# Earlier second layer norm of batch 0: statistics, normalisation and transposes moved within work windows 4 and 5

A Trainium2 kernel in Tile, reviewed for correctness before it was run.

## The reference

~~~python
import numpy as np
import jax
import jax.numpy as jnp
def _softmax(x, axis=-1):
    return jax.nn.softmax(x, axis=axis)
def _gelu(x):
    return jax.nn.gelu(x, approximate=True)
def _silu(x):
    return jax.nn.silu(x)
def _sigmoid(x):
    return jax.nn.sigmoid(x)
def _layernorm(x, axis=-1, eps=1e-05):
    m = jnp.mean(x, axis=axis, keepdims=True)
    v = jnp.var(x, axis=axis, keepdims=True)
    return (x - m) / jnp.sqrt(v + eps)
def _scatter_add(tgt, idx, src, axis=0):
    return tgt.at[idx].add(src)
def _segment_sum(src, seg, n):
    return jax.ops.segment_sum(src, seg, n)
kernel_name = 'mk_xattn_seq_d1_seqx_r4_95ed9b'
def setup_inputs(seed: int=0):
    np.random.seed(seed)
    _w = jnp.asarray
    def _rec_inputs():
        import jax
        import jax.numpy as jnp
        _rk = jax.random.key(seed)
        x = 7.22e-05 + 1 * jax.random.normal(jax.random.fold_in(_rk, 1), (4, 512, 512), jnp.float32)
        _lenS = 512 - jax.random.randint(jax.random.fold_in(_rk, 7), (4,), 0, max(1, 512 // 4) + 1, jnp.int32)
        _lenS2 = 512 - jax.random.randint(jax.random.fold_in(_rk, 8), (4,), 0, max(1, 512 // 4) + 1, jnp.int32)
        _ctx_2048P = jax.random.normal(jax.random.fold_in(_rk, 11), (4, 16, 512), jnp.float32)
        _ctx_2048c = jax.random.dirichlet(jax.random.fold_in(_rk, 511), 0.3 * jnp.ones((16,), jnp.float32), (4, 512))
        _ctx_2048t = jnp.einsum('bsk,bkd->bsd', _ctx_2048c, _ctx_2048P)
        _ctx_2048t = _ctx_2048t * jax.lax.rsqrt(jnp.mean(jnp.square(_ctx_2048t)) + 1e-12) * 0.953939
        ctx_2048 = 2.81802e-05 + 1.00001 * (_ctx_2048t + 0.3 * jax.random.normal(jax.random.fold_in(_rk, 611), (4, 512, 512), jnp.float32))
        _validS = jnp.arange(512)[None, :] < _lenS[:, None]
        _validS2 = jnp.arange(512)[None, :] < _lenS2[:, None]
        _causal = jnp.tril(jnp.ones((512, 512), dtype=bool))
        mask_BxS2_bf1 = jnp.ones((4, 512), dtype=bool)
        return (x, ctx_2048, mask_BxS2_bf1)
    x, ctx_2048, mask_BxS2_bf1 = _rec_inputs()
    def _L0_xattn_setup():
        import jax, jax.numpy as jnp
        import numpy as np
        D = 512
        H = 16
        HD = D // H
        INNER = 4 * D
        EPS = 1e-05
        def layer_norm(x, w, b):
            mu = jnp.mean(x, axis=-1, keepdims=True)
            var = jnp.mean(jnp.square(x - mu), axis=-1, keepdims=True)
            return (x - mu) * jax.lax.rsqrt(var + EPS) * w + b
        key = jax.random.key(seed)
        ks = jax.random.split(key, 12)
        B, LQ, LK = (4, 256, 512)
        std = 0.02
        inp = {'hidden_states': jax.random.normal(ks[0], (B, LQ, D), jnp.float32), 'encoder_hidden_states': jax.random.normal(ks[1], (B, LK, D), jnp.float32), 'encoder_attention_mask': jnp.ones((B, LK), dtype=bool), 'ln1_w': jnp.ones((D,), jnp.float32), 'ln1_b': jnp.zeros((D,), jnp.float32), 'q_w': jax.random.normal(ks[2], (D, D), jnp.float32) * std, 'q_b': jnp.zeros((D,), jnp.float32), 'k_w': jax.random.normal(ks[3], (D, D), jnp.float32) * std, 'k_b': jnp.zeros((D,), jnp.float32), 'v_w': jax.random.normal(ks[4], (D, D), jnp.float32) * std, 'v_b': jnp.zeros((D,), jnp.float32), 'cproj_w': jax.random.normal(ks[5], (D, D), jnp.float32) * std, 'cproj_b': jnp.zeros((D,), jnp.float32), 'ln2_w': jnp.ones((D,), jnp.float32), 'ln2_b': jnp.zeros((D,), jnp.float32), 'fc_w': jax.random.normal(ks[6], (D, INNER), jnp.float32) * std, 'fc_b': jnp.zeros((INNER,), jnp.float32), 'proj_w': jax.random.normal(ks[7], (INNER, D), jnp.float32) * std, 'proj_b': jnp.zeros((D,), jnp.float32)}
        return inp
    _L0_xattn_all = _L0_xattn_setup()
    _L0_xattn_in = {k: v for k, v in _L0_xattn_all.items() if k in ('ln1_w', 'ln1_b', 'q_w', 'q_b', 'k_w', 'k_b', 'v_w', 'v_b', 'cproj_w', 'cproj_b', 'ln2_w', 'ln2_b', 'fc_w', 'fc_b', 'proj_w', 'proj_b')}
    del _L0_xattn_all
    return {'x': x, 'ctx_2048': ctx_2048, 'mask_BxS2_bf1': mask_BxS2_bf1, 'L0_xattn_ln1_w': _L0_xattn_in['ln1_w'], 'L0_xattn_ln1_b': _L0_xattn_in['ln1_b'], 'L0_xattn_q_w': _L0_xattn_in['q_w'], 'L0_xattn_q_b': _L0_xattn_in['q_b'], 'L0_xattn_k_w': _L0_xattn_in['k_w'], 'L0_xattn_k_b': _L0_xattn_in['k_b'], 'L0_xattn_v_w': _L0_xattn_in['v_w'], 'L0_xattn_v_b': _L0_xattn_in['v_b'], 'L0_xattn_cproj_w': _L0_xattn_in['cproj_w'], 'L0_xattn_cproj_b': _L0_xattn_in['cproj_b'], 'L0_xattn_ln2_w': _L0_xattn_in['ln2_w'], 'L0_xattn_ln2_b': _L0_xattn_in['ln2_b'], 'L0_xattn_fc_w': _L0_xattn_in['fc_w'], 'L0_xattn_fc_b': _L0_xattn_in['fc_b'], 'L0_xattn_proj_w': _L0_xattn_in['proj_w'], 'L0_xattn_proj_b': _L0_xattn_in['proj_b']}
def reference(x, ctx_2048, mask_BxS2_bf1, L0_xattn_ln1_w, L0_xattn_ln1_b, L0_xattn_q_w, L0_xattn_q_b, L0_xattn_k_w, L0_xattn_k_b, L0_xattn_v_w, L0_xattn_v_b, L0_xattn_cproj_w, L0_xattn_cproj_b, L0_xattn_ln2_w, L0_xattn_ln2_b, L0_xattn_fc_w, L0_xattn_fc_b, L0_xattn_proj_w, L0_xattn_proj_b):
    import jax
    import jax.numpy as jnp
    def _L0_xattn_ref(hidden_states, encoder_hidden_states, encoder_attention_mask, ln1_w, ln1_b, q_w, q_b, k_w, k_b, v_w, v_b, cproj_w, cproj_b, ln2_w, ln2_b, fc_w, fc_b, proj_w, proj_b):
        import jax, jax.numpy as jnp
        import numpy as np
        D = 512
        H = 16
        HD = D // H
        INNER = 4 * D
        EPS = 1e-05
        def layer_norm(x, w, b):
            mu = jnp.mean(x, axis=-1, keepdims=True)
            var = jnp.mean(jnp.square(x - mu), axis=-1, keepdims=True)
            return (x - mu) * jax.lax.rsqrt(var + EPS) * w + b
        B, LQ, _ = hidden_states.shape
        LK = encoder_hidden_states.shape[1]
        residual = hidden_states
        x = layer_norm(hidden_states, ln1_w, ln1_b)
        q = (x @ q_w + q_b).reshape(B, LQ, H, HD).transpose(0, 2, 1, 3)
        k = (encoder_hidden_states @ k_w + k_b).reshape(B, LK, H, HD).transpose(0, 2, 1, 3)
        v = (encoder_hidden_states @ v_w + v_b).reshape(B, LK, H, HD).transpose(0, 2, 1, 3)
        scale = 1.0 / np.sqrt(HD).astype(np.float32)
        scores = jnp.einsum('bhqd,bhkd->bhqk', q, k) * scale
        mask = encoder_attention_mask[:, None, None, :]
        mask_value = jnp.finfo(scores.dtype).min
        scores = jnp.where(mask, scores, mask_value)
        attn = jax.nn.softmax(scores, axis=-1)
        out = jnp.einsum('bhqk,bhkd->bhqd', attn, v)
        out = out.transpose(0, 2, 1, 3).reshape(B, LQ, D)
        out = out @ cproj_w + cproj_b
        hidden = out + residual
        residual = hidden
        y = layer_norm(hidden, ln2_w, ln2_b)
        y = jax.nn.gelu(y @ fc_w + fc_b, approximate=True)
        y = y @ proj_w + proj_b
        return residual + y
    x = _L0_xattn_ref(x, ctx_2048, mask_BxS2_bf1, L0_xattn_ln1_w, L0_xattn_ln1_b, L0_xattn_q_w, L0_xattn_q_b, L0_xattn_k_w, L0_xattn_k_b, L0_xattn_v_w, L0_xattn_v_b, L0_xattn_cproj_w, L0_xattn_cproj_b, L0_xattn_ln2_w, L0_xattn_ln2_b, L0_xattn_fc_w, L0_xattn_fc_b, L0_xattn_proj_w, L0_xattn_proj_b)
    return x
_drawn_inputs = setup_inputs
def setup_inputs(seed=0):
    import zlib
    import numpy as np
    out = dict(_drawn_inputs(seed))
    spreads = {'L0_xattn_ln1_w': (1.0, 0.6),
     'L0_xattn_ln1_b': (0.0, 0.8),
     'L0_xattn_q_b': (0.0, 0.8),
     'L0_xattn_k_b': (0.0, 0.8),
     'L0_xattn_v_b': (0.0, 0.1),
     'L0_xattn_cproj_b': (0.0, 0.1),
     'L0_xattn_ln2_w': (1.0, 0.2),
     'L0_xattn_ln2_b': (0.0, 0.342),
     'L0_xattn_fc_b': (0.0, 0.1),
     'L0_xattn_proj_b': (0.0, 0.1)}
    factors = {'L0_xattn_q_w': 7.391, 'L0_xattn_k_w': 7.323}
    for name, (base, spread) in spreads.items():
        noise = np.random.default_rng([zlib.crc32(name.encode()), seed]).standard_normal(out[name].shape)
        drawn = base * np.exp(spread * noise) if base else spread * noise
        out[name] = jnp.asarray(drawn.astype(out[name].dtype))
    for name, factor in factors.items():
        out[name] = (out[name] * factor).astype(out[name].dtype)
    return out
~~~

## The kernel before

This version passed the check below.

~~~python
from contextlib import ExitStack
import numpy as np
import concourse.bass as bass
import concourse.tile as tile
from concourse import mybir
from concourse.bass import ts
from concourse.masks import make_identity
from concourse._compat import with_exitstack
F32 = mybir.dt.float32
U8 = mybir.dt.uint8
AF = mybir.ActivationFunctionType
ALU = mybir.AluOpType
PSUM = bass.MemoryType.PSUM
FMAX = float(np.finfo(np.float32).max)
EPS = 1e-5
P = 128
B, L, D, H = 4, 512, 512, 16
HD = D // H
INNER = 4 * D
NT = L // P
ND = D // P
NG = ND
HG = H // NG
NF = INNER // P
NQ = 4
FQ = NF // NQ
NI = P // HD
NW = B * NG
AHEAD = 3
SPLIT = 1
FIRST = 2
LAG = 4
IN_G = (1, 3, 5, 7)
IN_XE = (25, 27, 29, 31)
AT = {u: (u - 5) // 2 for u in (5, 7, 9, 11, 13, 15, 17, 19, 53, 55, 57, 59, 61, 63)}
BY_ACT = ((1, 1), (1, 2))
NORM_ACT = BY_ACT + ((2, 0),)
MW = 8
WARM = 9
PW = 2 * NT * HG * HD
LN1W, LN1B, QB, KB, LN2W, LN2B, FCB = 0, 4, 8, 12, 16, 20, 24
NVEC = 24 + NF
@with_exitstack
def xattn_block(ctx: ExitStack, tc: tile.TileContext, x, encT, mask, q_w, k_w, v_w, c_w, fc_w, p_w, vecs, rows, out):
    nc = tc.nc
    scale = float(np.float32(1.0) / np.sqrt(HD).astype(np.float32))
    def pools(stack, **bufs):
        return [stack.enter_context(tc.tile_pool(name=n, bufs=k)) for n, k in bufs.items()]
    const, keep, hids, tiles, small = pools(ctx, const=1, keep=1, hids=6, tiles=4, small=4)
    dram = ctx.enter_context(tc.tile_pool(name="dram", bufs=1, space=bass.MemoryType.DRAM))
    ps_acc = ctx.enter_context(tc.tile_pool(name="ps_acc", bufs=4, space=PSUM))
    att = ctx.enter_context(ExitStack())
    one, two, five = pools(att, one=1, two=2, five=5)
    ps_sc = att.enter_context(tc.tile_pool(name="ps_sc", bufs=1, space=PSUM))
    ctx.enter_context(tc.manual_schedule())
    ident = const.tile([P, P], F32, tag="ident", name="ident")
    vec = const.tile([P, NVEC], F32, tag="vec", name="vec")
    row = const.tile([P, 3, D], F32, tag="row", name="row")
    m8 = one.tile([P, L], U8, tag="m8", name="m8")
    nhalf = const.tile([P, NT], F32, tag="nhalf", name="nhalf")
    qb = const.tile([P, NG], F32, tag="qb", name="qb")
    wc = one.tile([P, ND, D], F32, tag="wc", name="wc")
    xe = one.tile([P, NI * (PW + 2 * HD)], F32, tag="xe", name="xe")
    gt = const.tile([P, NI * (PW + 2 * HD)], F32, tag="gt", name="gt")
    eT, xT = (xe[:, i * ND * L : (i + 1) * ND * L].rearrange("p (d l) -> p d l", d=ND) for i in range(2))
    gT = [gt[:, i * FQ * L : (i + 1) * FQ * L].rearrange("p (k l) -> p k l", k=FQ) for i in range(2)]
    pbt = const.tile([P, NF * D], F32, tag="pbt", name="pbt")
    ptt = const.tile([P, 3 * (NF // 2) * (D // 2)], F32, tag="ptt", name="ptt")
    pb = pbt.rearrange("p (c i n) -> p c i n", c=NF // 2, i=2)
    pt = ptt.rearrange("p (s c n) -> p s c n", s=3, c=NF // 2)
    ys = const.tile([P, 3, 2, L // 2], F32, tag="ys", name="ys")
    wsum = const.tile([P, 2, 3, 2, P], F32, tag="wsum", name="wsum")
    def k_q(w, i):
        n = w % 4 * 2 + i
        return pbt[:, n * D : (n + 1) * D]
    def mlp_w(n):
        n = n % MW + MW
        return pbt[:, n * D : (n + 1) * D]
    def score_tile():
        n = count[2] % 6
        count[2] += 1
        n = n // 2 * 4 + n % 2
        return ptt[:, n * D : (n + 1) * D]
    def score_pair():
        n = (count[2] - 1) % 6 // 2 * 4
        return ptt[:, n * D : (n + 2) * D]
    def kqv_w(w, i):
        n = 4 * i + 2 + w % 2
        return ptt[:, n * D : (n + 1) * D].rearrange("p (d f) -> p d f", d=ND)
    S = {}
    count = [0, 0, 0, 0, 0]
    Q = [nc.sync]
    def acc_tile(name):
        return ps_acc.tile([P, D], F32, tag="acc", name=name)
    def ln_stat(key, t, src):
        if t == 0:
            S["mv", key] = small.tile([P, NT, 2], F32, tag="mv", name=f"mv{key[0]}_{key[1]}")
        st = small.tile([P, 6], F32, tag="st", name=f"st{key[0]}_{key[1]}_{t}")
        nc.vector.bn_stats(st, src)
        nc.vector.bn_aggr(S["mv", key][:, t, :], st)
    def ln_rs(key):
        ve = small.tile([P, NT], F32, tag="ve", name=f"ve{key[0]}_{key[1]}")
        nc.gpsimd.tensor_scalar(ve, S["mv", key][:, :, 1], EPS, 1.0, ALU.add, ALU.mult)
        rs = small.tile([P, NT], F32, tag="rs", name=f"rs{key[0]}_{key[1]}")
        nc.gpsimd.tensor_tensor(rs, ve, nhalf, ALU.pow)
        S["rs", key] = rs
        if key in NORM_ACT:
            nm = small.tile([P, NT], F32, tag="nm", name=f"nm{key[0]}_{key[1]}")
            nc.gpsimd.tensor_tensor(nm, S["mv", key][:, :, 0], rs, ALU.mult)
            nc.gpsimd.tensor_scalar(nm, nm, -1.0, 0.0, ALU.mult, ALU.add)
            S["nm", key] = nm
    def ln_norm(key, t, dst, src):
        if key in NORM_ACT:
            nc.scalar.activation(
                dst, src, AF.Identity, bias=S["nm", key][:, t : t + 1], scale=S["rs", key][:, t : t + 1]
            )
            return
        nc.vector.tensor_scalar(
            dst, src, S["mv", key][:, t, 0:1], S["rs", key][:, t : t + 1], ALU.subtract, ALU.mult
        )
    def ln_turn(key, d, xn, dst):
        w, bi = (LN1W, LN1B) if key[0] == 1 else (LN2W, LN2B)
        tp = acc_tile(f"tp{key[0]}_{key[1]}_{d}")
        for t in range(NT):
            nc.tensor.transpose(tp[:, ts(t, P)], xn[t][:, ts(d, P)], ident)
        wd, bd = vec[:, w + d : w + d + 1], vec[:, bi + d : bi + d + 1]
        if d in (1, 2) and key not in BY_ACT:
            nc.vector.tensor_scalar(dst[:, d, :], tp, wd, bd, ALU.mult, ALU.add)
        else:
            nc.scalar.activation(dst[:, d, :], tp, AF.Identity, bias=bd, scale=wd)
    def queue(b):
        return Q[0] if b else nc.sync
    def load_enc(b):
        for d in range(ND):
            queue(b).dma_start(out=eT[:, d, :], in_=encT[b, ts(d, P), :])
    def load_x(b):
        S["xn", b] = [tiles.tile([P, D], F32, tag="xn", name=f"xn1_{b}_{t}") for t in range(NT)]
        for t in range(NT):
            queue(b).dma_start(out=S["xn", b][t], in_=x[b, ts(t, P), :])
    def ln1(b, part):
        xn = S["xn", b]
        for t in range(NT):
            if part == 2:
                ln_norm((1, b), t, xn[t], xn[t])
            elif t // 2 == part:
                ln_stat((1, b), t, xn[t])
        if part == 1:
            ln_rs((1, b))
    def ln1_turn(b, d):
        ln_turn((1, b), d, S["xn", b], xT)
    def load_mask(b, queue):
        queue.dma_start(out=m8, in_=mask[b : b + 1, :].broadcast_to([P, L]))
    def make_mb(b):
        mb = one.tile([P, L], F32, tag="mb", name=f"mb_{b}")
        nc.vector.tensor_scalar(mb, m8, 0.0, FMAX, ALU.is_equal, ALU.mult)
        if b + 1 < B:
            load_mask(b + 1, nc.gpsimd)
        S["mb", b] = mb
    def load_w(w, queue=None, names=("wk", "wq", "wv")):
        if w >= NW:
            return
        g = w % NG
        for i, (n, src) in enumerate((("wk", k_w), ("wq", q_w), ("wv", v_w))):
            if n in names:
                S[n, w] = kqv_w(w, i)
                (queue or Q[0]).dma_start(out=S[n, w], in_=src[:, g, :, :])
    def prep_k(w):
        b, g = divmod(w, NG)
        kT = k_q(w, 0)
        acc = acc_tile(f"acck_{w}")
        for d in range(ND):
            nc.tensor.matmul(acc, S["wk", w][:, d, :], eT[:, d, :], start=(d == 0), stop=(d == ND - 1))
        load_w(w + 2, names=("wk",))
        nc.scalar.activation(kT, acc, AF.Identity, bias=vec[:, KB + g : KB + g + 1], scale=1.0)
        S["kT", w] = kT
    def prep_q(w):
        b, g = divmod(w, NG)
        qT = k_q(w, 1)
        acc = acc_tile(f"accq_{w}")
        for d in range(ND):
            nc.tensor.matmul(acc, S["wq", w][:, d, :], xT[:, d, :], start=(d == 0), stop=(d == ND - 1))
        load_w(w + 2, names=("wq",))
        nc.scalar.activation(qT, acc, AF.Identity, bias=qb[:, g : g + 1], scale=-scale)
        S["qT", w] = qT
    def prep_v(w):
        b = w // NG
        v = five.tile([P, NT, P], F32, tag="v", name=f"v_{w}")
        acc = acc_tile(f"accv_{w}")
        for t in range(NT):
            for d in range(ND):
                nc.tensor.matmul(
                    acc[:, ts(t, P)], eT[:, d, ts(t, P)], S["wv", w][:, d, :],
                    start=(d == 0), stop=(d == ND - 1),
                )
        load_w(w + 2, names=("wv",))
        nc.scalar.copy(v, acc.rearrange("p (t f) -> p t f", t=NT))
        S["v", w] = v
        if w:
            v_bias(w)
    def v_bias(w):
        v, bias = S["v", w], row[:, 2, ts(w % NG, P)]
        nc.gpsimd.tensor_tensor(v, v, bias[:, None, :].broadcast_to([P, NT, P]), ALU.add)
    def scores(w, qt):
        if qt == 0:
            S["sums", w] = small.tile([P, NT, HG], F32, tag="sums", name=f"sums_{w}")
        qT, kT, sums = S["qT", w], S["kT", w], S["sums", w]
        sc = ps_sc.tile([P, HG, L], F32, tag="sc", name=f"sc_{w}_{qt}")
        for h in range(HG):
            r = slice(h * HD, (h + 1) * HD)
            nc.tensor.matmul(sc[:, h, :], qT[r, ts(qt, P)], kT[r, :], start=True, stop=True)
        for h in range(HG):
            s = score_tile()
            mn = small.tile([P, 1], F32, tag="mn", name=f"mn_{w}_{qt}_{h}")
            nc.vector.tensor_tensor_reduce(
                out=s, in0=sc[:, h, :], in1=S["mb", w // NG], scale=1.0, scalar=FMAX,
                op0=ALU.add, op1=ALU.min, accum_out=mn,
            )
            nc.scalar.activation(s, s, AF.Exp, bias=mn, scale=-1.0, accum_out=sums[:, qt, h : h + 1])
            if h % 2:
                S["ps", w, qt, h // 2] = score_pair()
    def turn(w, qt):
        half, q = divmod(qt, 2)
        if q == 0:
            S["tb", w, half] = two.tile([P, NI, PW + 2 * HD], F32, tag="tb", name=f"tb_{w}_{half}")
        tb = S["tb", w, half]
        tv = tb[:, :, :PW].rearrange("p j (a t h q) -> p a h t j q", a=2, t=NT, h=HG)
        two_heads = [(tv[:, q, 2 * k : 2 * k + 2], S["ps", w, qt, k]) for k in range(HG // 2)]
        for k in range(HG // 2 - q):
            nc.vector.transpose(*two_heads[k])
        if q == 0:
            return
        rs = small.tile([P, 2, HG], F32, tag="rsum", name=f"rsum_{w}_{half}")
        nc.vector.reciprocal(rs, S["sums", w][:, 2 * half : 2 * half + 2, :])
        rr = one.tile([P, 2, HG, HD], F32, tag="rr", name=f"rr_{w}_{half}")
        nc.scalar.copy(rr, rs[:, :, :, None].broadcast_to([P, 2, HG, HD]))
        nc.vector.transpose(*two_heads[-1])
        nc.vector.transpose(
            tb[:, :, PW:].rearrange("p j (a q) -> p a j q", a=2), rr.rearrange("p a h d -> p (a h d)")
        )
        waiting.append((w, half))
        if w < NW - 1 or half == 0:
            exchange()
    waiting, held = [], []
    def exchange():
        while waiting:
            w, half = waiting[0]
            if 2 * w + half not in IN_G + IN_XE:
                if held:
                    return
                held.append((w, half))
            waiting.pop(0)
            copies(w, half)
    def copies(w, half):
        tb = S["tb", w, half]
        pair = 2 * w + half
        if pair in IN_G or pair in IN_XE:
            pT = (gt if pair in IN_G else xe).rearrange("p (i n) -> p i n", i=NI)
        else:
            pT = one.tile([P, NI, PW + 2 * HD], F32, tag="pT", name=f"pT_{w}_{half}")
        for d in range(NI):
            for i in (0, 2, 1, 3):
                j = (i + d) % NI
                q = nc.scalar if w == NW - 1 and half and i % 2 else nc.sync
                q.dma_start(out=pT[ts(j, HD), i], in_=tb[ts(i, HD), j])
        S["pT", w, half] = pT
    def attend(w, half):
        b, g = divmod(w, NG)
        if g == 0 and half == 0:
            S["oT", b] = one.tile([P, NG, L], F32, tag="oT", name=f"oT_{b}")
        v, pT = S["v", w], S["pT", w, half]
        av = acc_tile(f"av_{w}_{half}")
        o = S["oT", b][:, g, ts(half, 2 * P)]
        shape, kw = "p (a i q) -> p a i q", dict(a=2, i=NI)
        pv = pT[:, :, :PW].rearrange("p i (a t h q) -> p t h a i q", a=2, t=NT, h=HG)
        p = [[pv[:, t, h] for h in range(HG)] for t in range(NT)]
        r = pT[:, :, PW:].rearrange("p i (a q) -> p a i q", a=2)
        for t in range(NT):
            for h in range(HG):
                nc.tensor.matmul(
                    av[ts(h, HD), : 2 * P].rearrange(shape, **kw), v[:, t, ts(h, HD)], p[t][h],
                    start=(t == 0), stop=(t == NT - 1),
                )
        o, a = o.rearrange(shape, **kw), av[:, : 2 * P].rearrange(shape, **kw)
        nc.vector.tensor_tensor(o, a, r, ALU.mult)
        if (w, half) in held:
            held.remove((w, half))
        exchange()
    def add_row(h, i):
        nc.gpsimd.tensor_tensor(h, h, row[:, i, :], ALU.add)
    def stays(b, t):
        return b == 0 or b == SPLIT and t < 2
    def load_h(b, *ts_):
        if ("xa", b) not in S:
            S["xa", b] = dram.tile([L, D], F32, tag=f"xa{b}", name=f"xa{b}")
        for t in ts_:
            if b == B - 1:
                S["h", b, t] = k_q(t // 2, t % 2)
            else:
                pool, tag = (hids, "hid") if stays(b, t) else (tiles, "xn")
                S["h", b, t] = pool.tile([P, D], F32, tag=tag, name=f"h_{b}_{t}")
            Q[0].dma_start(out=S["h", b, t], in_=x[b, ts(t, P), :])
            if stays(b, t):
                S["hid", b, t] = S["h", b, t]
    def c_bias(b):
        for t in range(NT):
            add_row(S["h", b, t], 0)
    def cproj(b, t):
        h = S["h", b, t]
        acc = acc_tile(f"accc_{b}_{t}")
        for g in range(NG):
            nc.tensor.matmul(acc, S["oT", b][:, g, ts(t, P)], wc[:, g, :], start=(g == 0), stop=(g == NG - 1))
        nc.vector.tensor_tensor(h, acc, h, ALU.add)
        if not stays(b, t):
            (nc.sync if b == B - 1 else nc.gpsimd).dma_start(out=S["xa", b][ts(t, P), :], in_=h)
    def load_xn(b):
        for t in range(NT):
            S["h", b, t] = tiles.tile([P, D], F32, tag="xn", name=f"hn_{b}_{t}")
            Q[0].dma_start(out=S["h", b, t], in_=S["xa", b][ts(t, P), :])
    def load_hid(b, ts_):
        for t in ts_:
            if ("hid", b, t) not in S:
                S["hid", b, t] = hids.tile([P, D], F32, tag="hid", name=f"hid_{b}_{t}")
            Q[0].dma_start(out=S["hid", b, t], in_=S["xa", b][ts(t, P), :])
        for t in ts_:
            add_row(S["hid", b, t], 1)
    def stat2(b, t):
        ln_stat((2, b), t, S["h", b, t])
    def norm2(b, t):
        h = S["h", b, t]
        y = tiles.tile([P, D], F32, tag="xn", name=f"xn2_{b}_{t}") if stays(b, t) else h
        S.setdefault(("yn", b), {})[t] = y
        ln_norm((2, b), t, y, h)
    def proj_bias(b):
        for t in range(NT):
            if stays(b, t):
                add_row(S["hid", b, t], 1)
    def ln2_turn(b, d):
        if d == 0:
            S["yT", b] = keep.tile([P, ND, L], F32, tag="yT", name=f"yT_{b}")
        ln_turn((2, b), d, S["yn", b], S["yT", b])
    weights, products = [], []
    for b in range(SPLIT + 1):
        steps = [("fc", 0), ("fc", 1), ("p", 0), ("fc", 2), ("p", 1), ("fc", 3), ("p", 2), ("p", 3)]
        for name, q in steps if b < SPLIT else [(n, q) for n, q in steps if q < FIRST]:
            for k in range(FQ):
                last = len(products) + (k if name == "fc" else NT - 1)
                weights.append((name, b, q * FQ + k, last))
            products += [(name, b, q, k) for k in range(FQ)]
    weights += [("p", SPLIT, FIRST * FQ + k, None) for k in range(MW)]
    def load_mlp():
        while count[0] < len(weights) and (count[0] < MW or weights[count[0] - MW][3] < count[1]):
            name, b, f, _ = weights[count[0]]
            w = mlp_w(count[0])
            if name == "fc":
                w = w.rearrange("p (d f) -> p d f", d=ND)
            Q[0].dma_start(out=w, in_=fc_w[:, f, :, :] if name == "fc" else p_w[ts(f, P), :])
            S[name + "w", b, f] = w
            count[0] += 1
    NP = NF // 2
    HL = L // 2
    def sub(o, x0, x1, engine=None):
        (engine or nc.vector).tensor_tensor(o, x0, x1, ALU.subtract)
    def add(engine, o, x0, x1):
        engine.tensor_tensor(o, x0, x1, ALU.add)
    def a_sums(a11, a12, a21, a22, s1, s2, s3, s4, engine=None):
        add(engine or nc.vector, s1, a21, a22)
        sub(s3, a11, a21, engine)
        sub(s2, s1, a11, engine)
        sub(s4, a12, s2, engine)
    def b_sums(b11, b12, b21, b22, t1, t2, t3, t4):
        sub(t1, b12, b11)
        sub(t2, b22, t1)
        sub(t3, b22, b12)
        sub(t4, b21, t2)
    def y_blocks(b):
        return [S["yT", b][:, 2 * k : 2 * k + 2, j * HL : (j + 1) * HL] for k in range(2) for j in range(2)]
    def y_sums(b):
        y11, y12, y21, y22 = y_blocks(b)
        e = nc.vector if b else nc.gpsimd
        sub(ys[:, 0], y12, y11)
        sub(ys[:, 1], y22, ys[:, 0])
        sub(y12, y22, y12, e)
        sub(ys[:, 2], y21, ys[:, 1], e)
    def acc_half(name):
        return acc_tile(name).rearrange("p (i l) -> p i l", i=2)
    def fc_seven(b, c, g, a, s, half):
        y11, t3, y21, y22 = y_blocks(b)
        t1, t2, t4 = (ys[:, i] for i in range(3))
        s1, s2, s3, s4 = s
        q1, q26 = (acc_half(f"{n}_{b}_{c}") for n in ("q1", "q26"))
        q57, q34 = (half(f"{n}_{b}_{c}") for n in ("q57", "q34"))
        p1 = small.tile([P, HL], F32, tag="p1", bufs=1, name=f"p1_{b}_{c}")
        g = g.rearrange("p i (j l) -> p (i j) l", j=2)
        def product(o, x, y):
            for k in range(2):
                nc.tensor.matmul(o, x[:, k], y[:, k], start=(k == 0), stop=(k == 1))
        product(q1[:, 0], a[0][:, 0:2], y11)
        nc.scalar.copy(p1, q1[:, 0])
        product(q26[:, 0], a[0][:, 2:4], y21)
        product(q26[:, 1], s2, t2)
        add(nc.vector, g[:, 0:4:3], q26, p1[:, None, :].broadcast_to([P, 2, HL]))
        product(q57[:, 1], s3, t3)
        product(q57[:, 0], s1, t1)
        u2 = g[:, 3:4]
        add(nc.vector, g[:, 1:3], q57, u2.broadcast_to([P, 2, HL]))
        add(nc.vector, g[:, 3], q57[:, 0], g[:, 2])
        product(q34[:, 0], s4, y22)
        product(q34[:, 1], a[1][:, 2:4], t4)
        add(nc.vector, g[:, 1:3], q34, g[:, 1:3])
        for i in range(2):
            f = 2 * c + i
            h = g[:, 2 * i : 2 * i + 2]
            nc.scalar.activation(h, h, AF.Gelu_apprx_tanh, bias=vec[:, FCB + f : FCB + f + 1], scale=1.0)
    fc_pairs = [(b, c) for b in range(SPLIT) for c in range(NP)]
    def raw_pair(b, c):
        return [S["fcw", b, 2 * c + i] for i in range(2)]
    def fc_sums():
        while count[3] < len(fc_pairs) and count[3] < count[4] + 2:
            b, c = fc_pairs[count[3]]
            if ("fcw", b, 2 * c + 1) not in S:
                return
            x, y = raw_pair(b, c)
            s = wsum[:, count[3] % 2]
            a_sums(x[:, :2], x[:, 2:], y[:, :2], y[:, 2:], s[:, 0], s[:, 1], y[:, :2], s[:, 2], nc.gpsimd)
            S["ws", b, c] = s[:, 0], s[:, 1], y[:, :2], s[:, 2]
            count[3] += 1
    def fc(b, f):
        q, k = divmod(f, FQ)
        acc = acc_tile(f"accf_{b}_{f}")
        for d in range(ND):
            nc.tensor.matmul(acc, S["fcw", b, f][:, d, :], S["yT", b][:, d, :], start=(d == 0), stop=(d == ND - 1))
        nc.scalar.activation(
            gT[q % 2][:, k, :], acc, AF.Gelu_apprx_tanh, bias=vec[:, FCB + f : FCB + f + 1], scale=1.0
        )
        count[1] += 1
        load_mlp()
    def fc_by_pair(b, c):
        q, k = divmod(2 * c, FQ)
        fc_seven(b, c, gT[q % 2][:, k : k + 2, :], raw_pair(b, c), S["ws", b, c], acc_half)
        count[1] += 2
        count[4] += 1
        load_mlp()
        fc_sums()
    def proj(b, q, t):
        acc = acc_tile(f"accp_{b}_{q}_{t}")
        for k in range(FQ):
            nc.tensor.matmul(
                acc, gT[q % 2][:, k, ts(t, P)], S["pw", b, q * FQ + k], start=(k == 0), stop=(k == FQ - 1)
            )
        h = S["hid", b, t]
        nc.vector.tensor_tensor(h, acc, h, ALU.add)
        if q == NQ - 1:
            (nc.gpsimd if b == 0 else nc.sync).dma_start(out=out[b, ts(t, P), :], in_=h)
        count[1] += 1
        load_mlp()
        fc_sums()
    wa = [gt[:, i * 2048 : i * 2048 + 1024].rearrange("p (i d f) -> p i d f", i=2, d=ND) for i in range(2)]
    ws = [gt[:, i * 2048 + 1024 : i * 2048 + 2048].rearrange("p (i k f) -> p i k f", i=4, k=2) for i in range(2)]
    def load_wa(c):
        for i in range(2):
            nc.sync.dma_start(out=wa[c % 2][:, i], in_=fc_w[:, 2 * c + i, :, :])
    def sum_wa(c):
        a = wa[c % 2]
        a_sums(a[:, 0, :2], a[:, 0, 2:], a[:, 1, :2], a[:, 1, 2:], *(ws[c % 2][:, i] for i in range(4)))
    def p_sums(c):
        c = slice(c, c + 2)
        b11, b12, b21, b22 = (pb[:, c, k, j * HL : (j + 1) * HL] for k in range(2) for j in range(2))
        b_sums(b11, b12, b21, b22, pt[:, 0, c], pt[:, 1, c], b12, pt[:, 2, c])
    def last_mlps():
        last, = pools(ctx, last=1)
        ps_last = ctx.enter_context(tc.tile_pool(name="ps_last", bufs=4, space=PSUM))
        ga = last.tile([P, NP, 2, L], F32, tag="ga", name="ga")
        gs = last.tile([P, 3, NP, HL], F32, tag="gs", name="gs")
        hl = last.tile([P, NT, D], F32, tag="hl", name="hl")
        for t in range(NT):
            S["hid", SPLIT + 1, t] = hl[:, t]
        p1p, u2p, u3p = (last.tile([P, 2, HL], F32, tag=n, name=n) for n in ("p1p", "u2p", "u3p"))
        p1s = last.tile([P, 2, P], F32, tag="p1s", name="p1s")
        tt = last.tile([P, 4, 3, NP // 2, P], F32, tag="tt", name="tt")
        w_more = wsum.rearrange("p a s k f -> p (a s k) f")
        x_more = [
            gt[:, n : n + NP // 2 * P].rearrange("p (c n) -> p c n", c=NP // 2) for n in (1024, 1536, 3072)
        ]
        def more(i):
            return [w_more[:, 4 * n : 4 * n + 4] if i == 4 else tt[:, i, n] for n in range(3)]
        def quarters(m):
            return [m[:, i * NP // 2 : (i + 1) * NP // 2, ts(j, P)] for i in range(2) for j in range(2)]
        def w_sums(i, w):
            w11, w12, w21, w22 = quarters(w)
            t1, t2, t4 = more(i)
            return [lambda o=o, x=x, y=y: sub(o, x, y) for o, x, y in (
                (t1, w12, w11), (t2, w22, t1), (w12, w22, w12), (t4, w21, t2)
            )]
        def x_sums(x, free):
            x11, x21, x12, x22 = quarters(x)
            s1, s2, s4 = free if isinstance(free, list) else quarters(free)[:3]
            add(nc.vector, s1, x21, x22)
            sub(s2, s1, x11)
            sub(x21, x11, x21)
            sub(s4, x12, s2, nc.gpsimd)
        def forty_nine(b, name, o, x, w, free, i):
            x11, s3, x12, x22 = quarters(x)
            s1, s2, s4 = free if isinstance(free, list) else quarters(free)[:3]
            w11, t3, w21, w22 = quarters(w)
            t1, t2, t4 = more(i)
            r1, r26 = (acc_tile(f"{n}{name}_{b}").rearrange("p (i n) -> p i n", i=4) for n in ("r1", "r26"))
            r57, r34 = (
                ps_last.tile([P, 4, P], F32, tag="half", name=f"{n}{name}_{b}") for n in ("r57", "r34")
            )
            o = o.rearrange("p t (j n) -> p (t j) n", j=2)
            p1 = p1s[:, i % 2]
            def product(r, x, w):
                for c in range(NP // 2):
                    nc.tensor.matmul(r, x[:, c], w[:, c], start=(c == 0), stop=(c == NP // 2 - 1))
            product(r1[:, 0], x11, w11)
            nc.scalar.copy(p1, r1[:, 0])
            product(r26[:, 0], x12, w21)
            product(r26[:, 1], s2, t2)
            add(nc.vector, o[:, 0:4:3], r26[:, :2], p1[:, None, :].broadcast_to([P, 2, P]))
            product(r57[:, 1], s3, t3)
            product(r57[:, 0], s1, t1)
            add(nc.vector, o[:, 1:3], r57[:, :2], o[:, 3:4].broadcast_to([P, 2, P]))
            add(nc.vector, o[:, 3], r57[:, 0], o[:, 2])
            product(r34[:, 0], s4, w22)
            product(r34[:, 1], x22, t4)
            add(nc.vector, o[:, 1:3], r34[:, :2], o[:, 1:3])
        def half_tile(name):
            return ps_last.tile([P, 2, HL], F32, tag="half", name=name)
        def g_sums(c):
            c = slice(c, c + 2)
            a11, a12, a21, a22 = (ga[:, c, k, j * HL : (j + 1) * HL] for j in range(2) for k in range(2))
            a_sums(a11, a12, a21, a22, gs[:, 0, c], gs[:, 1, c], a21, gs[:, 2, c])
        def fc_pair(b, c, sums):
            sums()
            fc_seven(b, c, ga[:, c], [wa[c % 2][:, i] for i in range(2)],
                     [ws[c % 2][:, i] for i in range(4)], half_tile)
        def project(b, pairs, sums, turns, middle):
            g11, g12, g21, g22 = (ga[:, :, k, j * HL : (j + 1) * HL] for j in range(2) for k in range(2))
            b11, b12, b21, b22 = (pb[:, :, k, j * HL : (j + 1) * HL] for k in range(2) for j in range(2))
            t1, t2, t3, t4 = pt[:, 0], pt[:, 1], b12, pt[:, 2]
            s1, s2, s3, s4 = gs[:, 0], gs[:, 1], g21, gs[:, 2]
            def product(o, a, w, ts_=range(2)):
                for t in ts_:
                    for c in pairs:
                        nc.tensor.matmul(
                            o[:, t], a[:, c, ts(t, P)], w[:, c], start=(c == pairs[0]), stop=(c == pairs[-1])
                        )
            def hid(i, j, t):
                return S["hid", b, 2 * i + t][:, j * HL : (j + 1) * HL]
            def join(engine, i, j, src):
                for t in range(2):
                    add(engine, hid(i, j, t), src[:, t], hid(i, j, t))
            def store(i, j):
                for t in range(2):
                    nc.sync.dma_start(out=out[b, ts(2 * i + t, P), j * HL : (j + 1) * HL], in_=hid(i, j, t))
            q1 = acc_half(f"q1p_{b}")
            steps = [(t, c) for c_ in (pairs[:-1], pairs[-1:]) for t in range(2) for c in c_]
            for n, (t, c) in enumerate(steps):
                nc.tensor.matmul(
                    q1[:, t], g11[:, c, ts(t, P)], b11[:, c],
                    start=n == 0, stop=c == pairs[-1], skip_group_check=t > 0,
                )
            nc.scalar.copy(p1p, q1)
            sums()
            if b > SPLIT:
                if b == B - 1:
                    x_sums(g12, x_more)
                else:
                    split(4)
                x_sums(s4, g11)
                if b == B - 1:
                    forty_nine(b, "2", u3p, g12, b21, x_more, 4)
                    q2 = u3p
                else:
                    q2 = acc_half(f"q2p_{b}")
                    product(q2, g12, b21)
                turns()
                join(nc.gpsimd, 0, 0, p1p)
                join(nc.gpsimd if b == B - 1 else nc.vector, 0, 0, q2)
                store(0, 0)
                x_sums(s2, g12)
                if b < B - 1:
                    split(4)
                forty_nine(b, "3", u3p, s4, b22, g11, 0)
                join(nc.gpsimd, 0, 1, u3p)
                x_sums(s3, s4)
                forty_nine(b, "6", u2p, s2, t2, g12, 1)
                add(nc.vector, u2p, u2p, p1p)
                x_sums(s1, s2)
                forty_nine(b, "7", u3p, s3, t3, s4, 2)
                add(nc.vector, u3p, u3p, u2p)
                for i, j, src in ((0, 1, u2p), (1, 0, u3p), (1, 1, u3p)):
                    join(nc.gpsimd, i, j, src)
                forty_nine(b, "5", p1p, s1, t1, s2, 3)
                join(nc.vector, 0, 1, p1p)
                join(nc.vector, 1, 1, p1p)
            else:
                q2 = acc_half(f"q2p_{b}")
                product(q2, g12, b21)
                turns()
                q3 = half_tile(f"q3p_{b}")
                product(q3, s4, b22)
                join(nc.vector, 0, 0, q2)
                join(nc.gpsimd, 0, 0, p1p)
                store(0, 0)
                q6 = acc_half(f"q6p_{b}")
                product(q6, s2, t2)
                add(nc.vector, u2p, q6, p1p)
                join(nc.vector, 0, 1, q3)
                q7 = half_tile(f"q7p_{b}")
                product(q7, s3, t3)
                add(nc.vector, u3p, q7, u2p)
                for i, j, src in ((0, 1, u2p), (1, 0, u3p), (1, 1, u3p)):
                    join(nc.gpsimd, i, j, src)
                q5 = half_tile(f"q5p_{b}")
                product(q5, s1, t1)
                join(nc.vector, 0, 1, q5)
                join(nc.vector, 1, 1, q5)
            store(0, 1)
            store(1, 1)
            middle()
            q4 = half_tile(f"q4p_{b}"), acc_half(f"q4p_{b}")
            for t in range(2):
                product(q4[t], g22, t4, (t,))
                add(nc.vector, hid(1, 0, t), q4[t][:, t], hid(1, 0, t))
                nc.sync.dma_start(out=out[b, ts(2 + t, P), :HL], in_=hid(1, 0, t))
        y_sums(SPLIT)
        half = FIRST * FQ // 2
        to_split = (
            w_sums(2, pb[:, :, 0, HL:]) + w_sums(3, pt[:, 0])
            + w_sums(0, pb[:, :, 1, HL:]) + w_sums(1, pt[:, 1]) + w_sums(4, pb[:, :, 1, :HL])
        )
        splits = {(B - 2, 1): 2, (B - 2, 3): 3, (B - 2, 5): 3, (B - 1, 1): 2, (B - 1, 3): 2}
        def split(n):
            for _ in range(n):
                to_split.pop(0)()
        for b, pairs, new in (
            (SPLIT, range(half, NP), range(half)), (SPLIT + 1, range(NP), ()), (SPLIT + 2, range(NP), ())
        ):
            for c in pairs:
                def sums(b=b, c=c):
                    if c + 1 < NP:
                        sum_wa(c + 1)
                    split(splits.get((b, c), 0))
                fc_pair(b, c, sums)
                if c + 2 < NP:
                    load_wa(c + 2)
                elif b + 1 < B:
                    load_wa(c + 2 - NP)
                if new:
                    n = (c - half + 2) % half
                    for i in range(2):
                        nc.sync.dma_start(out=pb[:, n, i, :], in_=p_w[ts(2 * n + i, P), :])
                if c % 2 == 0 and c != pairs[0]:
                    g_sums(c - 2)
                if b == B - 3 and c < NP - 1:
                    stat2(B - 1, c - pairs[0])
                if b == B - 2:
                    if c == 0:
                        stat2(b + 1, NT - 1)
                        ln_rs((2, b + 1))
                    for t in {4: (0,), 5: (1, 2), 7: (3,)}.get(c, ()):
                        norm2(b + 1, t)
            g_sums(NP - 2)
            def sums(b=b, new=new):
                for c in new[::2]:
                    p_sums(c)
                if b + 1 < B:
                    load_hid(b + 1, range(NT))
            def turns(b=b):
                if b + 1 < B:
                    run(turns2(b + 1))
                if b == SPLIT:
                    load_xn(B - 1)
            def middle(b=b):
                if b + 1 < B:
                    y_sums(b + 1)
                    sum_wa(0)
            project(b, pairs, sums, turns, middle)
    CHAIN, TURN = 3.4, 0.5
    def do(fn):
        return [(0.0, fn)]
    def A(w):
        if w >= NW:
            return []
        return [
            (CHAIN, lambda: prep_k(w)),
            (CHAIN, lambda: prep_q(w)),
            (CHAIN, lambda: prep_v(w)),
        ]
    def C(b):
        return [(CHAIN, lambda t=t: cproj(b, t)) for t in range(NT)]
    def turns1(b):
        return [(TURN, lambda d=d: ln1_turn(b, d)) for d in range(ND)]
    def turns2(b):
        return [(TURN, lambda d=d: ln2_turn(b, d)) for d in range(ND)]
    def FC(b, q):
        if b < SPLIT:
            return [(2 * CHAIN * 7 / 8, lambda c=c: fc_by_pair(b, c)) for c in range(q * FQ // 2, (q + 1) * FQ // 2)]
        return [(CHAIN, lambda f=f: fc(b, f)) for f in range(q * FQ, (q + 1) * FQ)]
    def PJ(b, q):
        return [(CHAIN, lambda t=t: proj(b, q, t)) for t in range(NT)]
    def inputs(b):
        ln = [(0.0, lambda part=part: ln1(b, part)) for part in range(3)]
        return do(lambda: load_x(b)), ln, turns1(b), do(lambda: load_enc(b))
    def run(work, budget=None):
        spent = 0.0
        while work and (budget is None or spent + work[0][0] / 2 <= budget):
            cost, fn = work.pop(0)
            fn()
            spent += cost
        return spent
    load_w(0, nc.sync, ("wk",))
    nc.scalar.dma_start(out=vec, in_=vecs)
    make_identity(nc, ident)
    nc.gpsimd.memset(nhalf, -0.5)
    load_enc(0)
    load_w(0, nc.sync, ("wv",))
    load_x(0)
    load_w(1, nc.sync, ("wk",))
    load_w(0, nc.sync, ("wq",))
    warm = acc_tile("warm")
    for _ in range(WARM):
        nc.tensor.matmul(warm[:, :P], ident, ident, start=True, stop=True)
    nc.sync.dma_start(out=row, in_=rows[None, :, :].broadcast_to([P, 3, D]))
    load_mask(0, nc.sync)
    load_w(1, nc.sync, ("wv", "wq"))
    load_mlp()
    for part in range(3):
        ln1(0, part)
    prep_k(0)
    prep_v(0)
    prep_k(1)
    run(turns1(0))
    x1, x2, x3, x4 = inputs(1)
    run(x1)
    load_h(0, *range(NT))
    nc.sync.dma_start(out=wc, in_=c_w)
    make_mb(0)
    nc.vector.tensor_scalar(qb, vec[:, QB : QB + NG], 0.0, -scale, ALU.add, ALU.mult)
    prep_q(0)
    v_bias(0)
    first = [[] for _ in range(NW)]
    later = [[] for _ in range(NW)]
    k2, q2, v2 = A(2)
    k3, q3, v3 = A(3)
    k4, q4, v4 = A(4)
    k5, q5, v5 = A(5)
    k6, q6, v6 = A(6)
    first[0] = (
        [(CHAIN, lambda: prep_v(1))], [v2, k2] + x2[:1], [k3, (CHAIN, lambda: (prep_v(3), load_enc(1)))] + x2[1:2],
        [(CHAIN, lambda: prep_q(1))]
    )
    first[1] = [q2] + x2[2:], [k4], [v4], [q3]
    first[2] = x3[:2] + [k5], x3[2:], [v5], [q4]
    first[3] = [q5], [k6], [v6], [q6] + do(lambda: c_bias(0))
    mlp = []
    for p in range(SPLIT):
        mlp += FC(p, 0) + FC(p, 1) + PJ(p, 0) + FC(p, 2) + PJ(p, 1) + FC(p, 3) + PJ(p, 2) + PJ(p, 3)
    mlp += FC(SPLIT, 0) + FC(SPLIT, 1) + PJ(SPLIT, 0) + PJ(SPLIT, 1)
    def some(n):
        taken = []
        while n > 0:
            n -= 1 if mlp[0][0] == CHAIN else 2
            taken.append(mlp.pop(0))
        assert n == 0
        return taken
    def hid_(b, *ts_):
        return do(lambda: load_hid(b, ts_))
    def h_(b, *ts_):
        return do(lambda: load_h(b, *ts_))
    def cb(b):
        return do(lambda: c_bias(b))
    def pb_(b):
        return do(lambda: proj_bias(b))
    def rs(b):
        return do(lambda: ln_rs((2, b)))
    def stat(b, *ts_):
        return do(lambda: [stat2(b, t) for t in ts_])
    def norm(b, *ts_):
        return do(lambda: [norm2(b, t) for t in ts_])
    x1, x2, x3, x4 = inputs(2)
    k, q, v = A(7)
    c, t2 = C(0), turns2(0)
    first[4] = x1 + [k, q, v] + x4
    later[4] = c[:1] + x2[:1] + c[1:2] + x2[1:2] + c[2:3] + x2[2:] + c[3:]
    k, q, v = A(8)
    first[5] = (
        [k] + stat(0, 0, 1, 2, 3) + rs(0) + do(fc_sums) + x3 + norm(0, 0, 1, 2, 3) + [v], [q] + t2 + do(lambda: y_sums(0)), some(2) + pb_(0), some(2)
    )
    k, q, v = A(9)
    x1, x2, x3, x4 = inputs(3)
    first[6] = [k, q] + some(4) + [v] + x1
    k, q, v = A(10)
    first[7] = [k, q] + x2[:1] + some(2) + x2[1:2] + some(2) + [v]
    k, q, v = A(11)
    first[8] = h_(1, 0, 1) + x2[2:] + [k, q] + x3[:2] + some(2) + x3[2:3] + [v] + x3[3:] + h_(1, 2, 3) + x4
    later[8] = cb(1) + C(1)
    k, q, v = A(12)
    first[9] = [q] + some(2) + [k] + some(2) + [v]
    k, q, v = A(13)
    first[10] = [k, q] + some(4) + [v]
    k, q, v = A(14)
    t2 = turns2(1)
    first[11] = (
        [k, q] + stat(1, 0, 1, 2, 3) + rs(1), some(2) + norm(1, 0, 1, 2, 3), some(1) + t2[:2] + [v],
        t2[2:] + pb_(1) + some(1) + h_(2, 2, 3, 0, 1)
    )
    k, q, v = A(15)
    c = C(2)
    first[12] = [k, q], cb(2) + [v], c[:2], c[2:]
    first[13] = some(1), some(1) + stat(2, 0, 1), some(1) + stat(2, 2, 3) + rs(2), some(2)
    first[14] = some(1) + norm(2, 0, 1), some(1) + norm(2, 2, 3), some(2), some(1)
    first[15] = hid_(1, 2, 3) + some(1), some(1), some(1), some(2)
    for w in range(NW):
        if w and w % NG == 0:
            make_mb(w // NG)
        work, rest = first[w], later[w]
        by_unit = isinstance(work, tuple)
        share = 0 if by_unit else sum(c for c, _ in work + rest) / NT
        due = 0.0
        for qt in range(NT):
            u = w * NT + qt
            pair = AT.get(u, (u - LAG) // 2 if u >= LAG and u % 2 == 0 else None)
            if pair in AT.values() and u not in AT:
                pair = None
            if pair is not None:
                attend(*divmod(pair, 2))
            scores(w, qt)
            turn(w, qt)
            if by_unit:
                run(work[qt])
                continue
            if qt == 2:
                work, rest = work + rest, []
            due += share / 2
            due -= run(work, due)
            due += share / 2
            due -= run(work, due)
        if not by_unit:
            run(work + rest)
    exchange()
    first_c = FIRST * FQ // 2
    load_h(B - 1, *range(NT))
    c_bias(B - 1)
    run(some(2))
    attend(NW - 1, 0)
    run(some(2))
    load_wa(first_c)
    run(some(2))
    p_sums(first_c)
    attend(NW - 1, 1)
    run(mlp)
    load_wa(first_c + 1)
    sum_wa(first_c)
    c = C(B - 1)
    run(c[:2])
    p_sums(first_c + 2)
    run(c[2:])
    att.close()
    last_mlps()
def kernel(**inputs):
    import concourse.bacc as bacc
    from concourse.bass_utils import run_bass_kernel_spmd
    a = {k.replace("L0_xattn_", ""): np.ascontiguousarray(v) for k, v in inputs.items()}
    def chunks(v):
        return v.reshape(-1, P).T
    def by_partition(w):
        return np.ascontiguousarray(w.reshape(-1, P, w.shape[1]).transpose(1, 0, 2))
    def by_chunk(w):
        return np.ascontiguousarray(w.reshape(-1, P, w.shape[1] // P, P).transpose(1, 2, 0, 3))
    arrays = {
        "x": a["x"],
        "encT": np.ascontiguousarray(a["ctx_2048"].transpose(0, 2, 1)),
        "mask": a["mask_BxS2_bf1"].view(np.uint8),
        "q_w": by_chunk(a["q_w"]),
        "k_w": by_chunk(a["k_w"]),
        "v_w": by_chunk(a["v_w"]),
        "c_w": by_partition(a["cproj_w"]),
        "fc_w": by_chunk(a["fc_w"]),
        "p_w": a["proj_w"],
        "vecs": np.ascontiguousarray(
            np.concatenate([chunks(a[n]) for n in ("ln1_w", "ln1_b", "q_b", "k_b", "ln2_w", "ln2_b", "fc_b")], axis=1)
        ),
        "rows": np.stack([a["cproj_b"], a["proj_b"], a["v_b"]]),
    }
    arrays = {f"{n}_dram": v for n, v in arrays.items()}
    nc = bacc.Bacc("TRN2", target_bir_lowering=False, num_devices=1, dynamic_dma_scratch_size=4096)
    args = [
        nc.dram_tensor(n, v.shape, mybir.dt.from_np(v.dtype), kind="ExternalInput").ap() for n, v in arrays.items()
    ]
    args.append(nc.dram_tensor("out_dram", (B, L, D), F32, kind="ExternalOutput").ap())
    with tile.TileContext(nc) as tc:
        xattn_block(tc, *args)
    r = run_bass_kernel_spmd(nc, [arrays], core_ids=[0])
    return r.results[0]["out_dram"]
~~~

## The change

The second layer norm of batch 0 should be ready sooner, so that its MLP can start earlier in window 5. Each row tile's statistics are taken in window 4 after the output projection has produced it, and the reciprocal deviation follows at the end of that window. Window 5 then opens with the four normalisations. The transposes into `yT` are issued ahead of the query projection.

~~~diff
--- before.py
+++ after.py
@@ -782,12 +782,14 @@
     x1, x2, x3, x4 = inputs(2)
     k, q, v = A(7)
     c, t2 = C(0), turns2(0)
     first[4] = x1 + [k, q, v] + x4
-    later[4] = c[:1] + x2[:1] + c[1:2] + x2[1:2] + c[2:3] + x2[2:] + c[3:]
+    later[4] = (
+        c[:1] + x2[:1] + c[1:2] + x2[1:2] + stat(0, 0) + c[2:3] + x2[2:] + stat(0, 1) + c[3:] + stat(0, 2, 3) + rs(0)
+    )
     k, q, v = A(8)
     first[5] = (
-        [k] + stat(0, 0, 1, 2, 3) + rs(0) + do(fc_sums) + x3 + norm(0, 0, 1, 2, 3) + [v], [q] + t2 + do(lambda: y_sums(0)), some(2) + pb_(0), some(2)
+        norm(0, 0, 1, 2, 3) + [k] + do(fc_sums) + x3 + [v], t2 + [q] + do(lambda: y_sums(0)), some(2) + pb_(0), some(2)
     )
     k, q, v = A(9)
     x1, x2, x3, x4 = inputs(3)
     first[6] = [k, q] + some(4) + [v] + x1
~~~

## The check

The check is the build for the chip, then a run in the instruction-level simulator with its race detector on. The run must end, and the outputs must be finite and agree with the reference within bounds. The ways it can end:

A. it passes
B. a data race: two accesses to the same memory (SBUF, PSUM or DRAM) that nothing orders, a PSUM bank conflict among them
C. a semaphore race: a wait that different increments can meet, or an increment or clear that is not ordered with a wait and can change what the wait sees
D. deadlock or hang: instructions wait on each other for ever, whether the build finds the cycle, the simulator stops, or the run times out
E. NaN or inf turns up in an output or on the way
F. wrong values: finite, but they differ from the reference by more than the check allows
G. a read of memory that was never written or still holds another tile's data, or an access out of bounds
H. the build refuses the kernel: no space, an operand or instruction that the hardware rules do not allow, or a check of the builder such as low-precision accumulation
I. the chip stops the program with an error

## The review, before the run

**Row tiles of tag "xn" (pool `tiles`, 4 slots): least trust.**
- `load_x(2)`, the `x1` in `first[4]`, allocates four tiles `xn1_2_0..3`. They fill all four slots.
- Their last readers are the transposes in `turns1(2)`, the `x3` taken from `inputs(2)`: `nc.tensor.transpose(tp[:, ts(t, P)], xn[t][:, ts(d, P)], ident)`. Each of the four `d` steps reads all four tiles, so no tile is finished before `d == 3`.
- `norm2(0, t)` also needs four such tiles. `stays(0, t)` is true, so `y = tiles.tile([P, D], F32, tag="xn", ...)`. Its first write is the normalisation.
- The old list ran `x3` and then `norm(0, 0, 1, 2, 3)`, so the slots were free by then. The new list is `norm(0, 0, 1, 2, 3) + [k] + do(fc_sums) + x3 + [v]`. The writer of the fifth tile now precedes the last readers of the first.

**Can another engine break the wait?**
- `NORM_ACT` contains `(2, 0)`, so the normalisation is a ScalarE `activation`. The kernel runs under `tc.manual_schedule()`, which suggests that each engine keeps the written order.
- ScalarE then stops at the first `norm2` until TensorE has done the `d == 3` transpose of `xn1_2_0`.
- Behind it on ScalarE are the evacuation of `acck_8` in `prep_k` and all four evacuations of `tp1_2_*`. `BY_ACT` contains `(1, 2)`, so VectorE takes none of them.
- `ps_acc` has 4 buffers. `acck_8`, `tp1_2_0`, `tp1_2_1` and `tp1_2_2` take them. `tp1_2_3` needs the one held by `acck_8`, which ScalarE must read first.
- The circle is: `norm2(0,0)` waits for the `tp1_2_3` transposes, these wait for the `acck_8` evacuation, and that waits behind `norm2(0,0)`. Enough PSUM buffers would remove this circle in execution, but the inverted slot order would remain for an in-order build.
- The rest of the file respects this order. `first[8]` puts `h_(1, 2, 3)`, which also draws "xn" tiles, after `x3[3:]`.
- The escape is a scheduler that lets the ready `prep_k` and `x3` work overtake the blocked normalisations.

**Statistics moved into window 4: safe.**
- `stat(0, 0)` follows `c[:1]`, `stat(0, 1)` follows `c[1:2]`, and `stat(0, 2, 3)` follows `c[3:]`. Each reads `S["h", 0, t]` after the add in `cproj`.
- `rs(0)` comes after all four and writes both `rs` and `nm`, so `norm2` finds its operands.
- The `mv`, `st`, `ve`, `rs` and `nm` tags have four slots each, and their older holders are finished.

**Pacing of window 4: unchanged.**
- The new items cost 0. The share is (3·3.4 + 4·3.4)/4 = 5.95.
- By the end of unit 2 the budget is 17.85, and `c[2]` needs 17.0 + 1.7 = 18.7. It still falls after `attend` at unit 19, which writes the second half of `oT`.

**Residual row `hid` of batch 0: safe.** `pb_(0)` adds the bias in unit 2 of window 5. The statistics and `norm2` read the tile earlier in program order.

**`t2` before `q` in unit 1: safe in itself.** The transposes read `yn` tiles written in unit 0. `y_sums(0)` still follows `t2`. `prep_q(8)` needs `xT` of batch 2, written by `x3` in unit 0.

**Later "xn" users: safe.** `load_x(3)` stands in `first[6]`, after `t2`.

**Numerics, shapes and dtypes.** The same instructions run on the same operands; only their order differs. No new PSUM or DRAM region is touched.

Chances: A 6%, B 1%, C 1%, D 83%, E 1%, F 1%, G 5%, H 2%, I 0%.

Forecast: D

## The result

The version deadlocked.

~~~text
DeadlockException: Deadlock detected!
Tile xn2_0_0_1428 (needed by I-1429, InstActivation from kernel.py::114) is waiting for a slot of tag 'xn' of pool 'tiles' (bufs=4); all of that tag's slots are held by xn1_2_0_1135, xn1_2_1_1136, xn1_2_2_1137, xn1_2_3_1138.
Tile tp1_2_3_1469 (needed by I-1470, InstMatmult from kernel.py::125) is waiting for a slot of tag 'acc' of pool 'ps_acc' (bufs=4); all of that tag's slots are held by acck_8_1436, tp1_2_0_1451, tp1_2_1_1457, tp1_2_2_1463.
If the tiles on a line above must be live at the same time, raise bufs= for their tag or give some of them another tag.
  line 895, in kernel: with tile.TileContext(nc) as tc:
~~~

## The repair

A later version passed the same check. Against the failing version:

~~~diff
--- before.py
+++ after.py
@@ -782,13 +782,13 @@
     x1, x2, x3, x4 = inputs(2)
     k, q, v = A(7)
     c, t2 = C(0), turns2(0)
-    first[4] = x1 + [k, q, v] + x4
-    later[4] = (
-        c[:1] + x2[:1] + c[1:2] + x2[1:2] + stat(0, 0) + c[2:3] + x2[2:] + stat(0, 1) + c[3:] + stat(0, 2, 3) + rs(0)
+    first[4] = (
+        x1 + [k, q], [v] + x4, c[:1] + x2[:1] + c[1:2] + x2[1:2] + stat(0, 0),
+        c[2:3] + x2[2:] + stat(0, 1) + c[3:] + x3 + stat(0, 2, 3) + rs(0)
     )
     k, q, v = A(8)
     first[5] = (
-        norm(0, 0, 1, 2, 3) + [k] + do(fc_sums) + x3 + [v], t2 + [q] + do(lambda: y_sums(0)), some(2) + pb_(0), some(2)
+        norm(0, 0, 1, 2, 3) + [k] + do(fc_sums) + [v], t2 + [q] + do(lambda: y_sums(0)), some(2) + pb_(0), some(2)
     )
     k, q, v = A(9)
     x1, x2, x3, x4 = inputs(3)
~~~

## Which parts matter

Each of these was run through the same check:

- only the part of the repair at lines 785 to 787 (from `first[4] = x1 + [k, q, v] + x4`) of the failing version: deadlocked, as before
- only the part of the repair at lines 791 to 791 (from `norm(0, 0, 1, 2, 3) + [k] + do(fc_sums) + x3 + [v], t2 + [q] + do(lamb`) of the failing version: gave wrong values ("output 0 (4, 512, 512): relative error 1.426e-01 (under 2e-2 is asked for); farthest at (2, 493, 426): 0.7737351059913635 for -0.7140398621559143")

## Why

**The fault.** `first[5]` opens with `norm(0, 0, 1, 2, 3)`, and `x3` comes later in the same list: `norm(0, 0, 1, 2, 3) + [k] + do(fc_sums) + x3 + [v]`. Here `x3` is `turns1(2)`, the four transpose steps that read the tiles of `load_x(2)` for the last time.

**Code order of the holders and waiters**
1. `x1` in `first[4]` runs `load_x(2)`. Its tiles `xn1_2_0` to `xn1_2_3` fill all four slots of tag "xn".
2. `norm2(0, 0)` opens `first[5]`. `stays(0, t)` is true, so it takes a new "xn" tile, `xn2_0_0`. `NORM_ACT` contains `(2, 0)`, so its writer is a ScalarE `activation`, I-1429.
3. `[k]` is `prep_k(8)`. It fills `acck_8`, which a ScalarE `activation` reads out.
4. `x3` fills `tp1_2_0` to `tp1_2_3`. `BY_ACT` contains `(1, 2)`, so ScalarE evacuates all four.

Each step of `ln_turn` reads all four `xn1_2_*` tiles. None of them is released before the transposes into `tp1_2_3`.

**The circle.** I-1429 waits for the last reader of an `xn1_2_*` tile, a `d == 3` transpose. The first write of `tp1_2_3`, I-1470, waits for a slot of "acc". The four slots are held by `acck_8` and `tp1_2_0` to `tp1_2_2`. Their readers all stand on ScalarE, after I-1429 in the code. The code runs under `tc.manual_schedule()`, and the message fits each engine keeping its written order: TensorE went on to `tp1_2_3` while ScalarE stood at I-1429.

In the passing version `x3` came before `norm`, so the "xn" readers preceded the new writers.

**The repair.** It moves `x3` to the last unit of window 4, after `x2[2:]` has normalised the tiles. It also lies after `prep_q(7)` in unit 0, the last reader of batch 1's `xT`, and before `prep_q(8)` in window 5. All readers of `xn1_2_*` now precede `norm2(0, 0)`. This cures the inverted order; no check is bypassed.

**What the partial runs decide**
- With only lines 785 to 787, `x3` stands in window 4 and again after `norm` in `first[5]`. The second copy still reads `xn1_2_*` after the new writers, and the run deadlocked.
- With only line 791, `x3` is nowhere. No reader is left behind `norm`, and the deadlock is gone. But `xT` is never rewritten for batch 2, so `prep_q(8)` to `prep_q(11)` read batch 1's. The run gave wrong values, with the farthest element in batch 2.

Removing `x3` from behind `norm` therefore ends the deadlock, and placing it in window 4 keeps the values right. Neither part is enough alone.

**Not at fault.** The early `stat` calls, `rs(0)` and `t2 + [q]` all stay in the passing repair. Turning `first[4]` into a tuple changes pacing and absorbs `later[4]`, which a tuple window never runs. Whether the paced list form with `x3` added would also pass is not run.

**Raising `bufs`.** For "acc" there is no room in this phase: `ps_acc` has four one-bank tiles, and `ps_sc` has one tile of 4 × 512 fp32, four banks more. That makes all eight banks. For "xn", eight slots would hold both sets of tiles; the free SBUF space is not shown, and this is not run.

**Not settled.** Placing `[k]` after `x3` would leave four "acc" slots for the four `tp1_2_*` tiles. That might open the circle with `norm` still in front; it is not run.

## On a chip

The build stopped here, so no program reached a chip. The same order with the same waits would hang there too: the Trainium skill's "PSUM — Partial Sum Buffer" page says the ScalarE queue is strict FIFO and matmuls start in program order, so no later ScalarE evacuation could overtake the blocked activation, and no later matmul the blocked transpose. This rests on that page and the code; it is not run.

## The review in hindsight

The review was right. The deciding step was counting both pools: "`acck_8`, `tp1_2_0`, `tp1_2_1` and `tp1_2_2` take them. `tp1_2_3` needs the one held by `acck_8`". Those are the four holders the message prints. Looking up `NORM_ACT` and `BY_ACT` put the blocked write and every `tp1_2_*` evacuation on ScalarE; with the ScalarE evacuation in `prep_k`, that closed the circle. Seeing an "xn" conflict alone would not have done so.

One clause, "the inverted slot order would remain for an in-order build", does not describe the build seen here. In the message, TensorE had reached I-1470 while I-1429 was still waiting on ScalarE, so the build let the two engines advance separately. The cycle it printed runs through the full "acc" pool and the shared engine as well as the inverted "xn" order; whether that order alone would stop the build is not run.

The review left one escape open, "a scheduler that lets the ready `prep_k` and `x3` work overtake". It weighed this against `tc.manual_schedule()`, and the result bears that weighing out.

## What to carry to other kernels

When work is moved earlier, list the tiles it writes first and check that the last readers of the tiles in those slots still stand ahead of it in the code. If they do not, and each engine keeps its written order, as under `tc.manual_schedule()`, ask which engine the blocked write stops, and whether those readers need anything from that engine, such as a PSUM slot it must evacuate. A step moved past such readers may have to take them along. Move them exactly once: in the runs here, a second copy still deadlocked and a missing copy gave wrong values.
